# A change to a kernel

A Trainium2 kernel in raw Bass. Each change is traced through the code before it is run; then its result is given, and at the end why.

## The inputs

From the reference program:

~~~python
kernel_name = 'mk_gps_d1_gnn_r32_6e814c'
~~~

The reference program's inputs, by name, type and shape:

~~~text
x: float32 [3125, 256]
src: int32 [50000]
dst: int32 [50000]
L0_gnn_W: float32 [8, 256, 256]
L0_gnn_att_src: float32 [8, 256]
L0_gnn_att_dst: float32 [8, 256]
L0_gnn_bias_gat: float32 [8, 256]
L0_gnn_gate_weights: float32 [8]
L0_gnn_ln_gamma: float32 [256]
L0_gnn_ln_beta: float32 [256]
L0_gnn_Wo: float32 [256, 256]
L0_gnn_bo: float32 [256]
L0_mix_w_norm1: float32 [256]
L0_mix_w_qkv: float32 [256, 768]
L0_mix_w_out: float32 [256, 256]
L0_mix_b_out: float32 [256]
L0_mix_w_norm2: float32 [256]
L0_ffn_gate_w: float32 [256, 16]
L0_ffn_gate_b: float32 [16]
L0_ffn_w1: float32 [16, 256, 512]
L0_ffn_b1: float32 [16, 512]
L0_ffn_w2: float32 [16, 512, 256]
L0_ffn_b2: float32 [16, 256]
L0_ffn_gamma: float32 [256]
L0_ffn_beta: float32 [256]
~~~

## The kernel

This version passes the check below. Parts that the changes do not touch are left out, as marked.

~~~python
from contextlib import ExitStack
import concourse.bass as bass
from concourse import mybir
P = 128
N, D, H = 3125, 256, 8
KD = D // P
NT = -(-N // P)
NP = NT * P
LAST = N - (NT - 1) * P
NE = 50000
CHUNKS = -(-NE // P)
DW = P // H
WINDOWS = -(-N // DW)
STEPS = CHUNKS + WINDOWS - 1
G, HG = 16, 8
GROUPS = -(-STEPS // G)
SJ = -(-(GROUPS * G) // P)
SP_ = SJ * P
ONE, AS = D, D + 1
# ... lines 20 to 27 left out
HD = D // QH
E, F, FK = 16, 512, 512 // P
# ... lines 30 to 37 stand in the diff
I32, U32 = mybir.dt.int32, mybir.dt.uint32
ALU = mybir.AluOpType
ACT = mybir.ActivationFunctionType
AX = mybir.AxisListType
ds = bass.ds
class Count:
    def __init__(self, sem, n=1, base=0):
        self.sem, self.n, self.base = sem, n, base
    def at(self, t, k=None):
        return self.base + t * self.n + (self.n if k is None else k)
    def again(self, tiles):
        return Count(self.sem, self.n, self.at(tiles - 1))
    def then(self, tiles, n=1):
        return Count(self.sem, n, self.at(tiles - 1))
def wait(eng, count, t, k=None):
    v = count.at(t, k)
    if not isinstance(v, int) or v > 0:
        eng.wait_ge(count.sem, v)
def pipeline(eng, n, stages, U=2, extra=2, between=None):
    L = max(lag for lag, _ in stages)
    start = L + extra
    turns = (n - start) // U
    for tau in range(start):
        for lag, stage in stages:
            if 0 <= tau - lag < n:
                t = tau - lag
                stage(t, t % U, t // U)
    if between:
        between()
    with eng.Fori(0, turns) as i:
        for u in range(U):
            for lag, stage in stages:
                t = start + u - lag
                stage(i * U + t, t % U, i + t // U)
    for tau in range(start + turns * U, n + L):
        for lag, stage in stages:
            if 0 <= tau - lag < n:
                t = tau - lag
                stage(t, t % U, t // U)
def tile(T, t, lo, hi):
    return T[:, t, lo:hi] if isinstance(t, int) else T[:, ds(t, 1), lo:hi].rearrange("p t f -> p (t f)")
def col(T, t, n=1):
    return T[:, t * n:t * n + n] if isinstance(t, int) else T[:, ds(t * n, n)]
def row(T, t):
    return T[t * P:(t + 1) * P, :] if isinstance(t, int) else T[ds(t * P, P), :]
def at_row(ap):
    return bass.IndirectOffsetOnAxis(ap=ap, axis=0)
class Line:
    def __init__(self, sem):
        self.sem, self.n = sem, 0
    def on(self, eng):
        self.eng = eng
        return self
    def do(self, ins):
        ins.then_inc(self.sem, 1)
        self.n += 1
        self.eng.wait_ge(self.sem, self.n)
class Loads:
    def __init__(self, sem):
        self.sem, self.n = sem, 0
    def expect(self, n):
        self.n += n
    def wait(self, eng, but=0):
        eng.wait_ge(self.sem, 16 * (self.n - but))
def build(nc, a, out):
    with ExitStack() as top:
        def dram(name, shape, dt=F32):
            return nc.dram_tensor(name, shape, dt, kind="Internal").ap()
        def sb(name, shape, dt=F32, ctx=top):
            return ctx.enter_context(nc.sbuf_tensor(name, shape, dt))
        def ps(ctx, name, shape=(P, 512)):
            return ctx.enter_context(nc.psum_tensor(name, list(shape), F32))
        def sem(name):
# ... lines 111 to 120 stand in the diff
        o += 16 + SJ
        tile_win, dst_no = cst[:, o:o + 2 * NT].rearrange("p (j t) -> p j t", t=NT), cst[:, o + 2 * NT:o + 2 * NT + 1]
# ... lines 123 to 125 left out
        from_end, part_row = cst[:, o:o + E], cst[:, o + E:o + 2 * E]
        o += 2 * E
        minus, same_head = cst[:, o:o + P], cst[:, o + P:o + 2 * P]
# ... lines 129 to 141 stand in the diff
        qT = qT_x2.rearrange("p (k n) -> p k n", k=KD)
# ... lines 143 to 153 left out
        consts = Loads(sem("consts_loaded"))
        moves = Loads(sem("sp_moved"))
        s_gate = sem("s_gate")
# ... lines 157 to 166 left out
        with ExitStack() as ctx:
# ... lines 168 to 222 left out
            with nc.Block() as block:
                @block.sync
                def _(sp):
                    sp.dma_start(cst[:, :], a["cst"][:, :]).then_inc(consts.sem, 16)
# ... lines 227 to 236 left out
                    def store(t, c, r):
                        wait(sp, a_sb, t)
                        sp.sem_inc(s_gate, 1)
                        wait(sp, copied, t)
                        sp.sem_inc(s_gate, 1)
                        sp.dma_start(row(node_rows, t), tile(xna, t, 0, RW)).then_inc(moves.sem, 16)
# ... lines 243 to 375 left out
                def _(dve):
                    line = v_chain.on(dve)
                    dve.memset(eps[:, 0:1], LN_EPS)
                    dve.memset(eps[:, 1:2], RMS_EPS)
                    dve.memset(eps[:, 2:3], 0.0)
# ... lines 381 to 387 stand in the diff
                    dve.wait_ge(ends_ps, 2)
                    for j in range(SJ):
                        line.do(dve.tensor_scalar(junk[:, :], pE[:, 0:C1], step_no[:, j:j + 1], None, ALU.is_lt, ALU.add, accum_out=cs[:, 0, j:j + 1]))
# ... lines 391 to 523 left out
            after = sb("after", [P, P], ctx=ctx)
# ... lines 525 to 542 left out
            has = sb("has", [P, SJ, DW], ctx=ctx)
            mm_ = sb("mm", [P, SJ, P], ctx=ctx)
# ... lines 545 to 572 left out
            lm_in, chain_ps, share, rs_ps = qk_sb.then(NT), a_sb.then(NT, 2), Count(sem("share"), 2), kv_done.then(NT)
# ... lines 574 to 937 left out
                    def store(i):
                        def stage(g):
                            k = 2 * g + i
                            for q in range(PARTS):
                                wait(sp, acced, g, i * HG + (q + 1) * HP)
                                sp.dma_start(agg_rows[k * HG + q * HP:k * HG + (q + 1) * HP, :, :].rearrange("s p f -> p s f"),
                                             acc[:, k % VA, q * HP:(q + 1) * HP, 0:D]).then_inc(s_agg[k % VA], 16)
                        return stage
# ... lines 946 to 967 left out
        y_all = sb("y_all", [P, NT, D], ctx=node_ctx)
        al = sb("al", [P, 2, NT, H], ctx=node_ctx)
        with ExitStack() as ctx:
# ... lines 971 to 977 left out
            md_win = dram("md_win", (2 * P * DW, 2 * H))
# ... lines 979 to 989 stand in the diff
            AG = sb("AG", [P, 2, H, D], ctx=ctx)
# ... lines 991 to 994 left out
            gtb = sb("gtb", [P, E], ctx=ctx)
# ... lines 996 to 1007 stand in the diff
            yt = sb("yt", [P, 2, D], ctx=ctx)
            yT = sb("yT", [P, 2, KD, P], ctx=ctx)
            pA = [ps(ctx, f"pa{i}") for i in range(4)]
            pW, pG, pX, pY = ps(ctx, "pW_"), ps(ctx, "pG_"), ps(ctx, "pX_"), ps(ctx, "pY_")
            consts.expect(4 + KD)
            s_AG, s_xo = [sem(f"s_AG{c}") for c in range(2)], [sem(f"s_xo{c}") for c in range(2)]
            lr_in, own_in, agg_in, aT_ps = Count(sem("lr_in")), Count(sem("own_in")), Count(sem("agg_in")), Count(sem("aT_ps"), 4)
            aT_a, aT_v, w_ps = Count(sem("aT_a"), 2), Count(sem("aT_v"), 2), Count(sem("w_ps"))
            nT_ps, nT_sb, g_ps, yT_ps, yT_sb = (Count(sem(n)) for n in ("nT_ps", "nT_sb", "g_ps", "yT_ps", "yT_sb"))
            s_scat = [sem(f"s_scat{c}") for c in range(2)]
            xt = sb("xt", [P, 2, D], ctx=ctx)
# ... lines 1019 to 1025 stand in the diff
            y_sum, y_mom, y_std, y_inv, y_out = y_norm = norm_counts("y")
            def clear(eng, half):
                eng.wait_ge(zero_in, 3)
# ... lines 1029 to 1035 stand in the diff
                    sp.dma_start(wn2[:, :], a["mix_w_norm2"].partition_broadcast(P)).then_inc(consts.sem, 16)
                    sp.wait_ge(s_mdw, 32)
# ... lines 1038 to 1040 left out
                    sp.dma_start(mdg[:, :, :, :], md_win[0:NP, :].rearrange("(t p) (i h) -> p t i h", p=P, h=H)).then_inc(moves.sem, 16)
                    moves.expect(1)
                    for k in range(KD):
                        sp.dma_start(W[:, k, :, :], a["W"][:, k * P:(k + 1) * P, :].rearrange("h p d -> p h d")).then_inc(consts.sem, 16)
# ... lines 1045 to 1071 stand in the diff
                        wait(pool, agg_in, t - 2)
                        pool.sem_inc(s_gate, 1)
                        pool.tensor_copy(lr[:, c:c + 1], col(last_row, t)).then_inc(lr_in.sem, 1)
                        wait(pool, lr_in, t)
                        pool.sem_inc(s_gate, 1)
                        pool.indirect_dma_start(AG[:, c, :, :].rearrange("p h f -> p (h f)"), None,
                                                agg_rows.rearrange("s (d h) f -> (s d) (h f)", h=H), at_row(lr[:, c:c + 1])).then_inc(s_AG[c], 16)
                    def with_bias(t, c, r):
# ... lines 1080 to 1082 left out
                    def with_x(t, c, r):
# ... lines 1084 to 1090 left out
                        pool.sem_inc(s_gate, 1)
                        pool.tensor_tensor(tile(x2, t, 0, D), tile(x2, t, 0, D), hw[:, c, :], ALU.add).then_inc(x_sum.sem, 1)
                        wait(pool, x_sum, t, 3)
                        pool.sem_inc(s_gate, 1)
                        pool.tensor_tensor(tile(x2, t, 0, D), tile(x2, t, 0, D), xt[:, c, :], ALU.add).then_inc(x_sum.sem, 1)
# ... lines 1096 to 1118 stand in the diff
                    act.wait_ge(al_in, 1)
                    act.activation(es[:, 2:4, :, :], es[:, 2:4, :, :], ACT.Exp).then_inc(al_ex, 1)
                    act.wait_ge(al_done, 1)
                    def scaled(t, c, r):
# ... lines 1123 to 1129 left out
                    def own_rows(t, c, r):
# ... lines 1131 to 1141 left out
                    def root(i, counts):
                        def stage(t, c, r):
                            wait(act, counts[1], t)
                            act.activation(st[:, c, i, 7:8], st[:, c, i, 7:8], ACT.Sqrt, bias=eps[:, 0:1]).then_inc(counts[2].sem, 1)
                        return stage
# ... lines 1147 to 1150 left out
                    def copy_y(t, c, r):
# ... lines 1152 to 1154 left out
                    def keep_y(t, c, r):
                        wait(act, y_out, t)
                        act.sem_inc(s_gate, 1)
                        act.activation(tile(y_all, t, 0, D), yt[:, c, :], ACT.Copy).then_inc(y_kept.sem, 1)
                    def move_y(t, c, r):
                        wait(act, y_kept, t)
# ... lines 1161 to 1174 stand in the diff
                    consts.wait(pe)
# ... lines 1176 to 1228 left out
                def _(dve):
                    def neighbours(lo, hi):
                        def stage(t, c, r):
                            if lo == 0:
                                dve.wait_ge(s_AG[c], (r + 1) * 16)
                                wait(dve, own_in, t)
                            for h in range(lo, hi):
                                ins = dve.scalar_tensor_tensor(out=own[:, c, h, :], in0=AG[:, c, h, :], scalar=al[:, 0, t, h:h + 1] if isinstance(t, int) else al[:, 0, ds(t, 1), h:h + 1].rearrange("p t h -> p (t h)"),
                                                               in1=own[:, c, h, :], op0=ALU.mult, op1=ALU.add)
                            if hi == H:
                                ins.then_inc(agg_in.sem, 1)
                        return stage
# ... lines 1241 to 1272 left out
                    def normalise(i, counts):
                        def stage(t, c, r):
                            wait(dve, counts[3], t)
                            if i:
                                wait(dve, yT_ps, t - 2)
                                wait(dve, y_kept, t - 2)
                            dve.tensor_scalar(yt[:, c, :] if i else res[:, c, :], source(i, t, c), st[:, c, i, 6:7], st[:, c, i, 7:8],
                                              ALU.subtract, ALU.mult).then_inc(counts[4].sem, 1)
                        return stage
                    def logits(t, c, r):
                        wait(dve, lg_ps, t)
                        wait(dve, rank_ps, t - 2)
                        dve.tensor_tensor(lgt[:, c, 0, :], pY[:, D:D + E], gtb[:, :], ALU.add).then_inc(lg_in.sem, 1)
                    def top(i):
# ... lines 1287 to 1293 stand in the diff
                                wait(dve, pick_kept, t - 2)
                            wait(dve, picked, t, i)
                            if step == 0:
                                ins = dve.tensor_reduce(value(k), lgt[:, c, k, :], AX.X, ALU.max)
# ... lines 1298 to 1306 stand in the diff
                                wait(dve, rank_ps, t - 1)
                                ins = dve.tensor_tensor(both[:, c, :], one_hot(0), one_hot(1), ALU.add)
                            ins.then_inc(picked.sem, 1)
                        return stage
                    def place(i):
                        def stage(t, c, r):
                            wait(dve, placed, t, i)
                            if i == 0:
                                wait(dve, rank_ps, t)
                                wait(dve, placed, t - 1)
                                ins = dve.tensor_tensor(tk[:, c, 1, :], pY[:, D + E:D + 2 * E], used[:, :], ALU.add)
                            elif i == 1:
                                ins = dve.tensor_tensor(used[:, :], pY[:, D + 2 * E:D + 3 * E], used[:, :], ALU.add)
                            elif i == 2:
                                ins = dve.tensor_tensor(prod2[:, c, :, :], tk[:, c, 1, :].unsqueeze(1).to_broadcast([P, 2, E]),
                                                        pick[:, c, 0:2 * E].rearrange("p (k e) -> p k e", k=2), ALU.mult)
                            elif i == 3:
                                ins = dve.tensor_reduce(pick[:, c, 2 * E:2 * E + 2], prod2[:, c, :, :], AX.X, ALU.add)
                            else:
                                if not isinstance(r, int) or r > 0:
                                    dve.wait_ge(s_scat[c], r * 32)
                                if isinstance(t, int) and t == NT - 1:
                                    ins = dve.scalar_tensor_tensor(out=slot_x[:, c, :], in0=pick[:, c, 2 * E:2 * E + 2], scalar=is_node, in1=spare_row, op0=ALU.mult, op1=ALU.add)
                                else:
# ... lines 1331 to 1336 stand in the diff
                    dve.reciprocal(ms[:, :], ms[:, :]).then_inc(scale_in, 1)
# ... lines 1338 to 1351 left out
                    PICK, L = [(7, top(i)) for i in range(10)], [(8, place(i)) for i in range(5)]
# ... lines 1353 to 1359 stand in the diff
                    dve.sem_inc(free_in, 1)
                    line.do(dve.tensor_tensor(te[:, 0, :], used[:, :], part_row, ALU.subtract))
                    line.do(dve.tensor_scalar(ti[:, :], te[:, 0, :], float(P - 1), None, ALU.add))
                    line.do(dve.tensor_scalar(ti[:, :], ti[:, :], 7, None, ALU.arith_shift_right))
                    line.do(dve.tensor_copy(te[:, 0, :], ti[:, :]))
                    line.do(dve.tensor_tensor_scan(te[:, 1, :], ones[:, 0:E], te[:, 0, :], 0.0, ALU.mult, ALU.add))
# ... lines 1366 to 1381 stand in the diff
        w2 = sb("w2", [P, E, FK, D], ctx=experts_ctx)
# ... lines 1383 to 1386 left out
        def load_weights(eng, e):
            eng.dma_start(w1[:, e, :, :], a["ffn_w1"][e, :, :].rearrange("(k p) f -> p k f", p=P)).then_inc(s_w[e % WS], 16)
            eng.dma_start(w2[:, e, :, :], a["ffn_w2"][e, :, :].rearrange("(k p) f -> p k f", p=P)).then_inc(s_w[e % WS], 16)
# ... lines 1390 to 1414 stand in the diff
                return eng.value_load(expert_of[0:1, j:j + 1] if isinstance(j, int) else expert_of[0:1, ds(j, 1)], min_val=0, max_val=E - 1)
# ... lines 1416 to 1431 stand in the diff
                    load_weights(sp, 0)
                    sp.dma_start(b1[:, :, :], a["ffn_b1"][:, :, :]).then_inc(consts.sem, 16)
# ... lines 1434 to 1446 left out
                    sp.dma_start(gb[:, :], a["ffn_gamma"].partition_broadcast(P)).then_inc(consts.sem, 16)
# ... lines 1448 to 1454 stand in the diff
                    sp.wait_ge(s_out, 16 * NT)
# ... lines 1456 to 1470 stand in the diff
                        e = expert(act, j)
                        wait(act, he_ps, j)
                        wait(act, ye_ps, j - 2)
                        act.sem_inc(s_gate, 1)
                        for f in range(FK):
# ... lines 1476 to 1499 stand in the diff
                        wait(pe, xeT_sb, j)
# ... lines 1501 to 1515 left out
                def _(dve):
# ... lines 1517 to 1520 left out
                    def take_w1(j, c, r):
# ... lines 1522 to 1526 left out
                    def add_b2(j, c, r):
                        if isinstance(j, int) and j == 0:
                            dve.wait_ge(b2_in, b2_from + 16)
                        e = expert(dve, j)
                        wait(dve, ye_ps, j)
# ... lines 1532 to 1591 stand in the diff
    p = np.arange(P)
    same_step = (p[:, None] // DW == np.arange(HG)[None, :]).repeat(H, axis=1)
    same_window = p[:, None] % (P // DW) == p[None, :] // DW
    window_in_tile = (np.arange(2)[None, :, None] * P + p[:, None, None]) // (P // DW) == np.arange(NT)[None, None, :]
    window_in_tile = window_in_tile.reshape(P, 2 * NT)
    parts = [np.eye(P), p[:, None] < p[None, :], np.ones((P, P)), same_window, np.tile(np.arange(16), (P, 1)),
# ... lines 1598 to 1605 stand in the diff
    g = {k: np.asarray(v) for k, v in inputs.items()}
    x = np.zeros((NP, D), g["x"].dtype)
# ... lines 1608 to 1621 left out
    a["tile_no"] = np.arange(TILES, dtype=np.float32).reshape(1, -1)
# ... lines 1623 to 1635 left out
~~~

## The check

Each version is built for the chip and then run in the instruction-level simulator with its race detector on. The run must end, and the outputs must be finite and agree with the reference within bounds. A version can fail by a data race, a semaphore race, a deadlock, NaN or inf, wrong values, a read of memory that it has not written, or a refusal by the build. The simulator fills memory that was never written with NaN and refuses most reads of bytes that still belong to an earlier tile.

## Change 1, to the kernel above

~~~diff
--- before.py
+++ after.py
@@ -30,8 +30,8 @@
 TILES = (2 * N + E * (P - 1)) // P
 SLOTS = TILES * P
 PART = NP + P
-REC = 2 * E + 5
-XW = D + 4
+REC = 2 * E + 4
+XW = D + 5
 SPARE = E * PART
 LN_EPS, RMS_EPS, ATT_EPS = 1e-5, 1e-6, 1e-6
 F32 = mybir.dt.float32
@@ -111,10 +111,10 @@
             return top.enter_context(nc.semaphore(name))
         node_rows = dram("node_rows", (NP, RW))
         ad_rows = dram("ad_rows", (NP, H))
-        v_rows = dram("v_rows", (NP + P, D))
-        xs_rows = dram("xs_rows", (SPARE + 3 * P, XW))
+        g_rows = dram("g_rows", (2 * NP + 2 * E * P, D))
+        xs_rows = dram("xs_rows", (SPARE + (E + 2) * P, XW))
         agg_rows = dram("agg_rows", (GROUPS * G, P, D))
-        cst = sb("cst", [P, 4 * P + 16 + SJ + 2 * NT + 1 + HG * H + 2 * E + 2 * P + G + 4 + NT + 1])
+        cst = sb("cst", [P, 4 * P + 16 + SJ + 2 * NT + 1 + HG * H + 2 * E + 2 * P + G + 4 + 2 * NT + 2 * E])
         ident, tri, ones, same_win = (cst[:, i * P:(i + 1) * P] for i in range(4))
         o = 4 * P
         iota16, step_no = cst[:, o:o + 16], cst[:, o + 16:o + 16 + SJ]
@@ -129,13 +129,11 @@
         o += 2 * P
         own_step, slot_code = cst[:, o:o + G], cst[:, o + G:o + G + 1]
         is_node, spare_row = cst[:, o + G + 1:o + G + 2], cst[:, o + G + 2:o + G + 4]
-        tok_no = cst[:, o + G + 4:o + G + 5 + NT]
+        place_no, fill_no = cst[:, o + G + 4:o + G + 4 + 2 * NT], cst[:, o + G + 4 + 2 * NT:o + G + 4 + 2 * NT + 2 * E]
         eps = sb("eps", [P, 3])
         last_row = sb("last_row", [P, NT], U32)
         last_step = sb("last_step", [P, 2], U32)
-        tok = sb("tok", [P, NT + 1], U32)
         used = sb("used", [P, E])
-        e_code = sb("e_code", [P, TILES])
         expert_of = sb("expert_of", [1, TILES], I32)
         row_of = sb("row_of", [1, TILES], I32)
         qT_x2 = sb("qT_x2", [P, NT * D])
@@ -381,7 +379,6 @@
                     line.do(dve.memset(vv[:, :, :, P:P + 1], 1.0))
                     consts.wait(dve)
                     line.do(dve.tensor_scalar(end_i[:, :], end_i[:, :], 4, None, ALU.arith_shift_right))
-                    line.do(dve.tensor_copy(tok[:, :], tok_no))
                     line.do(dve.tensor_scalar(ends[:, 0, :], end_i[:, :], -1.0, float(WINDOWS - 1), ALU.mult, ALU.add))
                     dve.tensor_tensor(ends[:, 1, :], ends[:, 0, :], ends[:, 2, :], ALU.add).then_inc(end_ready, 1)
                     line.do(dve.tensor_scalar(cs[:, 5, :], step_no, -1.0, None, ALU.add))
@@ -979,11 +976,12 @@
             s_mdw, al_in, al_ex, al_done, scale_in = sem("s_mdw"), sem("al_in"), sem("al_ex"), sem("al_done"), sem("scale_in")
             lr = sb("lr", [P, 2], U32, ctx)
             ti = sb("ti", [P, E], I32, ctx)
-            tj = sb("tj", [P, 2, TILES, E], ctx=ctx)
-            tv = sb("tv", [P, 4, TILES], ctx=ctx)
-            jn = sb("jn", [P, TILES], ctx=ctx)
+            tj = sb("tj", [1, 2, TILES, E], ctx=ctx)
+            tv = sb("tv", [1, 4, TILES], ctx=ctx)
+            jn = sb("jn", [1, TILES], ctx=ctx)
             free_row = sb("free_row", [1, E], I32, ctx)
-            fill_row = sb("fill_row", [P, XW], ctx=ctx)
+            zero = sb("zero", [P, D], ctx=ctx)
+            fill_tail = sb("fill_tail", [P, 2 * E, XW - D], ctx=ctx)
             te = sb("te", [P, 3, E], ctx=ctx)
             free_in, zero_in = sem("free_in"), sem("zero_in")
             cleared = sem("b2_in")
@@ -996,12 +994,12 @@
             xg = sb("xg", [P, 2, D], ctx=ctx)
             lgt = sb("lgt", [P, 2, 2, E], ctx=ctx)
             tk = sb("tk", [P, 2, 2, E], ctx=ctx)
-            last = sb("last_equal", [P, 2], ctx=ctx)
+            last = sb("last_equal", [P, 2, 2], ctx=ctx)
             both = sb("both", [P, 2, E], ctx=ctx)
             pick = sb("pick", [P, 2, REC], ctx=ctx)
             prod2 = sb("prod2", [P, 2, 2, E], ctx=ctx)
             slot_x = sb("slot_x", [P, 2, 2], U32, ctx)
-            ysc = sb("ysc", [P, 2, XW], ctx=ctx)
+            ysc = sb("ysc", [P, 2, 2, XW], ctx=ctx)
             res = sb("res", [P, 2, D], ctx=ctx)
             st = sb("st", [P, 2, 2, 8], ctx=ctx)
             nT = sb("nT", [P, 2, KD, P], ctx=ctx)
@@ -1019,7 +1017,8 @@
             hw_in = Count(sem("hw_in"))
             s_xt, x_sum = [sem(f"s_xt{c}") for c in range(2)], Count(sem("x_sum"), 4)
             picked, rank_ps, placed, pick_kept, y_moved = Count(sem("picked"), 10), Count(sem("rank_ps")), Count(sem("placed"), 5), Count(sem("pick_kept")), Count(sem("y_moved"))
-            lg_ps, lg_in, xg_in, xo_in, y_kept, tok_in = (Count(sem(n)) for n in ("lg_ps", "lg_in", "xg_in", "xo_in", "y_kept", "tok_in"))
+            lg_ps, lg_in, xg_in, xo_in, y_kept = (Count(sem(n)) for n in ("lg_ps", "lg_in", "xg_in", "xo_in", "y_kept"))
+            tail_in = Count(sem("tail_in"))
             def norm_counts(name):
                 return [Count(sem(name + "_sum")), Count(sem(name + "_mom"), 2), Count(sem(name + "_std")), Count(sem(name + "_inv")), Count(sem(name + "_out"))]
             r_sum, r_mom, r_std, r_inv, r_out = r_norm = norm_counts("res")
@@ -1029,7 +1028,8 @@
                 eng.wait_ge(free_in, 1)
                 for e in range(half, E, 3):
                     first = eng.value_load(free_row[0:1, e:e + 1], min_val=0, max_val=E * PART - P)
-                    eng.dma_start(xs_rows[ds(first, P), :], fill_row[:, :]).then_inc(s_scat[0] if half == 2 else cleared, 16)
+                    eng.dma_start(xs_rows[ds(first, P), 0:D], zero[:, :]).then_inc(s_scat[0] if half == 2 else cleared, 16)
+                    eng.dma_start(xs_rows[ds(first, P), D:XW], fill_tail[:, e, :]).then_inc(s_scat[0] if half == 2 else cleared, 16)
             with nc.Block() as block:
                 @block.sync
                 def _(sp):
@@ -1045,27 +1045,25 @@
                     sp.dma_start(betb[:, :], a["ffn_beta"].partition_broadcast(P)).then_inc(consts.sem, 16)
                     sp.dma_start(gtw[:, :, :], a["ffn_gate_w"].rearrange("(k p) n -> p k n", p=P)).then_inc(consts.sem, 16)
                     sp.dma_start(gtb[:, :], a["ffn_gate_b"].partition_broadcast(P)).then_inc(consts.sem, 16)
-                    sp.dma_start(jn[:, :], a["tile_no"][0, :].partition_broadcast(P)).then_inc(consts.sem, 16)
-                    def store(t, c, r):
-                        wait(sp, y_kept, t)
-                        sp.dma_start(row(v_rows, t), tile(y_all, t, 0, D)).then_inc(s_xo[c], 16)
+                    sp.dma_start(jn[:, :], a["tile_no"][:, :]).then_inc(consts.sem, 16)
                     def load_x(t, c, r):
                         wait(sp, x_sum, t - 2)
                         sp.dma_start(xt[:, c, :], row(a["x"], t)).then_inc(s_xt[c], 16)
                     for c in range(NT // HX):
                         sp.dma_start(x2[:, c * HX:(c + 1) * HX, :], mix_rows[c * HX * P:(c + 1) * HX * P, :].rearrange("(t p) f -> p t f", p=P)).then_inc(s_hx[min(c, 1)], 16)
-                    pipeline(sp, NT, [(0, load_x), (7, store)])
+                    pipeline(sp, NT, [(0, load_x)])
                     clear(sp, 0)
-                    sp.dma_start(xs_rows[SPARE:SPARE + P, :], fill_row[:, :]).then_inc(cleared, 16)
-                    sp.dma_start(v_rows[NP:NP + P, :], fill_row[:, 0:D]).then_inc(cleared, 16)
-                    for c in range(2):
-                        sp.wait_ge(s_xo[c], 16 * len(range(c, NT, 2)))
-                    sp.wait_ge(cleared, 16 * (E - len(range(2, E, 3)) + 2))
+                    spare = xs_rows[SPARE:SPARE + E * P, :].rearrange("(i p) f -> p i f", p=P)
+                    sp.dma_start(spare[:, :, 0:D], zero[:, :].unsqueeze(1).to_broadcast([P, E, D])).then_inc(cleared, 16)
+                    sp.dma_start(spare[:, :, D:XW], fill_tail[:, E:2 * E, :]).then_inc(cleared, 16)
+                    sp.wait_ge(cleared, 32 * (E - len(range(2, E, 3)) + 1))
                 @block.gpsimd
                 def _(pool):
-                    pool.memset(fill_row[:, 0:D], 0.0).then_inc(zero_in, 1)
-                    pool.memset(fill_row[:, D + 1:XW], 0.0).then_inc(zero_in, 1)
-                    pool.tensor_copy(fill_row[:, D:D + 1].bitcast(U32), tok[:, NT:NT + 1]).then_inc(zero_in, 1)
+                    pool.memset(zero[:, :], 0.0).then_inc(zero_in, 1)
+                    pool.memset(fill_tail[:, :, 1:XW - D], 0.0).then_inc(zero_in, 1)
+                    pool.tensor_copy(fill_tail[:, :, 0].bitcast(U32), fill_no).then_inc(zero_in, 1)
+                    pool.memset(ysc[:, :, 0, D + 1:D + 2], 1.0)
+                    pool.memset(ysc[:, :, 1, D + 1:D + 2], 0.0)
                     for j in range(2):
                         pool.indirect_dma_start(mdw[:, j, :], None, md_rows.rearrange("(s d) m -> s (d m)", d=DW), at_row(last_step[:, j:j + 1])).then_inc(s_mdw, 16)
                     def gather(t, c, r):
@@ -1096,23 +1094,18 @@
                     def with_beta(t, c, r):
                         wait(pool, y_out, t)
                         pool.tensor_tensor(tile(x2, t, 0, D), tile(x2, t, 0, D), betb[:, :], ALU.add).then_inc(xo_in.sem, 1)
-                    def with_token(t, c, r):
-                        if not isinstance(r, int) or r > 0:
-                            pool.wait_ge(s_scat[c], r * 32)
-                        pool.sem_inc(s_gate, 1)
-                        pool.tensor_copy(ysc[:, c, D:D + 1].bitcast(U32), col(tok, t)).then_inc(tok_in.sem, 1)
                     def scatter(t, c, r):
                         wait(pool, placed, t)
                         wait(pool, y_moved, t)
+                        wait(pool, tail_in, t)
                         wait(pool, pick_kept, t)
-                        wait(pool, tok_in, t)
                         pool.sem_inc(s_gate, 1)
                         for k in range(2):
-                            pool.indirect_dma_start(xs_rows[:, :], at_row(slot_x[:, c, k:k + 1]), ysc[:, c, :], None).then_inc(s_scat[c], 16)
-                    pipeline(pool, NT, [(0, gather), (2, with_x), (3, with_bias), (6, with_beta), (7, with_token), (8, scatter)])
+                            pool.indirect_dma_start(xs_rows[:, :], at_row(slot_x[:, c, k:k + 1]), ysc[:, c, k, :], None).then_inc(s_scat[c], 16)
+                    pipeline(pool, NT, [(0, gather), (2, with_x), (3, with_bias), (6, with_beta), (9, scatter)])
                     clear(pool, 2)
                     for c in range(2):
-                        pool.wait_ge(s_scat[c], 32 * len(range(c, NT, 2)) + (1 - c) * 16 * len(range(2, E, 3)))
+                        pool.wait_ge(s_scat[c], 32 * len(range(c, NT, 2)) + (1 - c) * 32 * len(range(2, E, 3)))
                 @block.scalar
                 def _(act):
                     act.activation(ms[:, :], ms[:, :], ACT.Sqrt, bias=eps[:, 1:2]).then_inc(rms_in, 1)
@@ -1161,14 +1154,17 @@
                         if not isinstance(r, int) or r > 0:
                             act.wait_ge(s_scat[c], r * 32)
                         act.sem_inc(s_gate, 1)
-                        act.activation(ysc[:, c, 0:D], tile(y_all, t, 0, D), ACT.Copy).then_inc(y_moved.sem, 1)
-                    def keep_pick(t, c, r):
+                        for k in range(2):
+                            ins = act.activation(ysc[:, c, k, 0:D], tile(y_all, t, 0, D), ACT.Copy)
+                        ins.then_inc(y_moved.sem, 1)
+                    def keep_values(t, c, r):
                         wait(act, picked, t)
                         if not isinstance(r, int) or r > 0:
                             act.wait_ge(s_scat[c], r * 32)
                         act.sem_inc(s_gate, 1)
-                        act.activation(ysc[:, c, D + 1:XW], pick[:, c, 2 * E + 2:REC], ACT.Copy).then_inc(pick_kept.sem, 1)
-                    pipeline(act, NT, [(8, keep_pick), (4, root(0, r_norm)), (5, root(1, y_norm)), (2, copy_a), (4, copy_n), (5, keep_y), (5, copy_y), (2, scaled), (0, own_rows), (7, move_y)])
+                        act.activation(ysc[:, c, :, D + 2:D + 4], pick[:, c, 2 * E + 2:REC].unsqueeze(1).to_broadcast([P, 2, 2]), ACT.Copy)
+                        act.activation(ysc[:, c, :, D + 4], pick[:, c, 2 * E + 2:2 * E + 3].to_broadcast([P, 2]), ACT.Copy, scale=-1.0).then_inc(pick_kept.sem, 1)
+                    pipeline(act, NT, [(8, keep_values), (4, root(0, r_norm)), (5, root(1, y_norm)), (2, copy_a), (4, copy_n), (5, keep_y), (5, copy_y), (2, scaled), (0, own_rows), (8, move_y)])
                     clear(act, 1)
                 @block.tensor
                 def _(pe):
@@ -1287,7 +1283,6 @@
                         def stage(t, c, r):
                             one_hot = lambda k: pick[:, c, k * E:(k + 1) * E]
                             value = lambda k: pick[:, c, 2 * E + 2 + k:2 * E + 3 + k]
-                            last_of = lambda k: last[:, c:c + 1] if k else pick[:, c, REC - 1:REC]
                             k, step = divmod(i, 5)
                             if i == 0:
                                 wait(dve, lg_in, t)
@@ -1298,9 +1293,9 @@
                             elif step == 1:
                                 ins = dve.scalar_tensor_tensor(out=tk[:, c, 0, :], in0=lgt[:, c, k, :], scalar=value(k), in1=from_end, op0=ALU.is_equal, op1=ALU.mult)
                             elif step == 2:
-                                ins = dve.tensor_reduce(last_of(k), tk[:, c, 0, :], AX.X, ALU.max)
+                                ins = dve.tensor_reduce(last[:, c, k:k + 1], tk[:, c, 0, :], AX.X, ALU.max)
                             elif step == 3:
-                                ins = dve.tensor_scalar(one_hot(k), from_end, last_of(k), None, ALU.is_equal)
+                                ins = dve.tensor_scalar(one_hot(k), from_end, last[:, c, k:k + 1], None, ALU.is_equal)
                             elif k == 0:
                                 ins = dve.scalar_tensor_tensor(out=lgt[:, c, 1, :], in0=one_hot(0), scalar=-3e38, in1=lgt[:, c, 0, :], op0=ALU.mult, op1=ALU.add)
                             else:
@@ -1331,6 +1326,10 @@
                                     ins = dve.tensor_scalar(slot_x[:, c, :], pick[:, c, 2 * E:2 * E + 2], 0.0, None, ALU.add)
                             ins.then_inc(placed.sem, 1)
                         return stage
+                    def own_place(t, c, r):
+                        if not isinstance(r, int) or r > 0:
+                            dve.wait_ge(s_scat[c], r * 32)
+                        dve.tensor_scalar(ysc[:, c, :, D].bitcast(U32), col(place_no, t, 2), 0.0, None, ALU.add).then_inc(tail_in.sem, 1)
                     line = v_chain.on(dve)
                     line.do(dve.tensor_copy(used[:, :], part_row))
                     dve.wait_ge(rms_in, 1)
@@ -1353,7 +1352,7 @@
                     pipeline(dve, NT, [(4, residual), (5, node_out), (4, stats(0, r_norm)), (6, logits), L[0], (5, stats(1, y_norm)), L[1], PICK[0],
                                        (4, moments(0, r_norm)), L[2], (5, moments(1, y_norm)), PICK[1], (1, neighbours(0, 1)), PICK[2], (1, neighbours(1, 2)), L[3],
                                        (4, inverse(0, r_norm)), PICK[3], (5, inverse(1, y_norm)), (1, neighbours(2, 3)), (4, normalise(0, r_norm)), PICK[4],
-                                       (5, normalise(1, y_norm)), L[4], (2, copy_a), PICK[5], (1, neighbours(3, 4)), PICK[6], (1, neighbours(4, 5)), PICK[7],
+                                       (5, normalise(1, y_norm)), L[4], (2, copy_a), (8, own_place), PICK[5], (1, neighbours(3, 4)), PICK[6], (1, neighbours(4, 5)), PICK[7],
                                        (1, neighbours(5, 6)), PICK[8], (1, neighbours(6, 7)), PICK[9], (1, neighbours(7, H))])
                     wait(dve, placed, NT - 1)
                     line.do(dve.tensor_copy(free_row[:, :], used[0:1, :]))
@@ -1366,16 +1365,14 @@
                     line.do(dve.tensor_tensor(te[:, 2, :], te[:, 1, :], te[:, 0, :], ALU.subtract))
                     line.do(dve.tensor_scalar(te[:, 2, :], te[:, 2, :], float(P), None, ALU.mult))
                     line.do(dve.tensor_tensor(te[:, 2, :], te[:, 2, :], part_row, ALU.subtract))
-                    line.do(dve.tensor_tensor(tj[:, 0, :, :], te[:, 1, :].unsqueeze(1).to_broadcast([P, TILES, E]), jn[:, :].unsqueeze(2).to_broadcast([P, TILES, E]), ALU.is_le))
-                    line.do(dve.tensor_tensor(tj[:, 1, :, :], tj[:, 0, :, :], te[:, 0, :].unsqueeze(1).to_broadcast([P, TILES, E]), ALU.mult))
+                    line.do(dve.tensor_tensor(tj[:, 0, :, :], te[0:1, 1, :].unsqueeze(1).to_broadcast([1, TILES, E]), jn[:, :].unsqueeze(2).to_broadcast([1, TILES, E]), ALU.is_le))
+                    line.do(dve.tensor_tensor(tj[:, 1, :, :], tj[:, 0, :, :], te[0:1, 0, :].unsqueeze(1).to_broadcast([1, TILES, E]), ALU.mult))
                     line.do(dve.tensor_reduce(tv[:, 0:2, :], tj[:, :, :, :], AX.X, ALU.add))
-                    line.do(dve.tensor_scalar(expert_of[:, :], tv[0:1, 0, :], float(E - 1), None, ALU.min))
+                    line.do(dve.tensor_scalar(expert_of[:, :], tv[:, 0, :], float(E - 1), None, ALU.min))
                     line.do(dve.tensor_tensor(tv[:, 1, :], jn[:, :], tv[:, 1, :], ALU.subtract))
-                    line.do(dve.tensor_scalar(tv[:, 2, :], tv[:, 0, :], float(E), float(P), ALU.is_lt, ALU.mult))
-                    line.do(dve.tensor_tensor(tv[:, 1, :], tv[:, 1, :], tv[:, 2, :], ALU.mult))
+                    line.do(dve.tensor_scalar(tv[:, 1, :], tv[:, 1, :], float(P), None, ALU.mult))
                     line.do(dve.tensor_scalar(tv[:, 3, :], tv[:, 0, :], float(PART), None, ALU.mult))
-                    line.do(dve.tensor_tensor(row_of[:, :], tv[0:1, 1, :], tv[0:1, 3, :], ALU.add))
-                    line.do(dve.tensor_scalar(e_code[:, :], tv[:, 0, :], -1.0, float(E), ALU.mult, ALU.add))
+                    line.do(dve.tensor_tensor(row_of[:, :], tv[:, 1, :], tv[:, 3, :], ALU.add))
         node_ctx.close()
         experts_ctx = ExitStack()
         w1 = sb("w1", [P, E, KD, F], ctx=experts_ctx)
@@ -1390,25 +1387,24 @@
         with ExitStack() as ctx:
             U = 6
             S3 = 3
-            TS = 6
-            xe = sb("xe", [P, S3, XW], ctx=ctx)
+            XS = 6
+            xe = sb("xe", [P, XS, XW], ctx=ctx)
             xeT = sb("xeT", [P, 2, KD, P], ctx=ctx)
             w1e = sb("w1e", [P, S3, KD, F], ctx=ctx)
             hT = sb("hT", [P, 2, FK, P], ctx=ctx)
             ye = sb("ye", [P, 2, D], ctx=ctx)
             yw = sb("yw", [P, 2, D], ctx=ctx)
-            tail = sb("tail", [P, TS, XW - D], ctx=ctx)
-            wt = sb("wt", [P, TS, 4], ctx=ctx)
+            wt = sb("wt", [P, XS, 4], ctx=ctx)
             pX = [ps(ctx, f"pXe{c}") for c in range(2)]
             pH = [ps(ctx, f"pHe{c}") for c in range(2)]
             pY = [ps(ctx, f"pYe{c}") for c in range(2)]
-            s_xe = [sem(f"s_xe{c}") for c in range(S3)]
+            s_xe = [sem(f"s_xe{c}") for c in range(XS)]
             s_ye = [sem(f"s_ye{c}") for c in range(2)]
             w_ready = sem("w_ready")
             xeT_ps, xeT_sb = xT_ps.again(NT), xT_sb.again(NT)
             w1_in, he_ps = Count(sem("w1_in")), Count(sem("he_ps"))
             he_sb, ye_ps, ye_sb = (Count(sem(n)) for n in ("he_sb", "ye_ps", "ye_sb"))
-            tail_in, share_ex, wt_in, yw_in = lg_in.again(NT), r_std.again(NT), picked.then(NT, 4), r_inv.again(NT)
+            own_y, yw_in, share_ex, wt_in = xg_in.again(NT), r_inv.again(NT), r_std.again(NT), picked.then(NT, 2)
             def nth(c, r, slots):
                 return r * (U // slots) + c // slots
             def expert(eng, j):
@@ -1416,16 +1412,16 @@
             def of_expert(T, e, k):
                 return T[:, ds(e, 1), k, :].rearrange("p e n -> p (e n)")
             VG = 5
-            v = w1[:, :, :, :].rearrange("p e k f -> p (e k f)")[:, 0:NT * D].rearrange("p (t f) -> p t f", f=D)
+            g = w1[:, :, :, :].rearrange("p e k f -> p (e k f)")[:, 0:NT * 2 * D].rearrange("p (t k f) -> p t k f", k=2, f=D)
             o = w2[:, :, :, :].rearrange("p e k f -> p (e k f)")[:, 0:NT * D].rearrange("p (t f) -> p t f", f=D)
             sf = sb("sf", [P, NT, 8], ctx=ctx)
             gb = sb("gb", [P, D], ctx=ctx)
             s_v = [sem(f"s_v{i}") for i in range(NT // VG)]
             consts.expect(2)
             b2_in = s_xo[0]
-            b2_from = 16 * len(range(0, NT, 2))
+            b2_from = 0
             s_out = sem("s_out")
-            v_sum, v_mom, v_sd, v_inv, o_half, o_in = (c.again(NT) for c in (r_sum, y_sum, y_std, y_inv, r_out, y_out))
+            v_in, v_sum, v_mom, v_sd, v_inv, o_half, o_in = (c.again(NT) for c in (lg_in, r_sum, y_sum, y_std, y_inv, r_out, y_out))
             with nc.Block() as block:
                 @block.sync
                 def _(sp):
@@ -1448,7 +1444,7 @@
                     for c in range(2):
                         sp.wait_ge(s_ye[c], 16 * (TILES // 2))
                     for t in range(NT):
-                        sp.dma_start(v[:, t, :], row(v_rows, t)).then_inc(s_v[t // VG], 16)
+                        sp.dma_start(g[:, t, :, :], g_rows[0:2 * NP, :].rearrange("(k t p) f -> t p k f", k=2, p=P)[t, :, :, :]).then_inc(s_v[t // VG], 16)
                     for t in range(NT):
                         wait(sp, o_in, t)
                         sp.dma_start(row(out, t), o[:, t, :]).then_inc(s_out, 16)
@@ -1456,15 +1452,17 @@
                 @block.scalar
                 def _(act):
                     def load(j, c, r):
-                        wait(act, xeT_ps, j - S3)
-                        wait(act, tail_in, j - S3)
-                        first = act.value_load(row_of[0:1, j:j + 1] if isinstance(j, int) else row_of[0:1, ds(j, 1)], min_val=0, max_val=SPARE)
-                        act.dma_start(xe[:, c % S3, :], xs_rows[ds(first, P), :]).then_inc(s_xe[c % S3], 16)
+                        wait(act, xeT_ps, j - XS)
+                        if not isinstance(j, int) or j >= XS:
+                            act.wait_ge(s_ye[c % 2], nth(c, r, 2) * 16 - 32)
+                        act.sem_inc(s_gate, 1)
+                        first = act.value_load(row_of[0:1, j:j + 1] if isinstance(j, int) else row_of[0:1, ds(j, 1)], min_val=0, max_val=SPARE + E * P - P)
+                        act.dma_start(xe[:, c, :], xs_rows[ds(first, P), :]).then_inc(s_xe[c], 16)
                     def second_share(j, c, r):
-                        wait(act, tail_in, j)
-                        wait(act, wt_in, j - TS)
+                        act.wait_ge(s_xe[c], (nth(c, r, XS) + 1) * 16)
+                        wait(act, yw_in, j - XS)
                         act.sem_inc(s_gate, 1)
-                        act.activation(wt[:, c, 0:1], tail[:, c, 1:2], ACT.Exp, scale=-1.0, bias=tail[:, c, 2:3]).then_inc(share_ex.sem, 1)
+                        act.activation(wt[:, c, 0:2], xe[:, c, D + 2:D + 4], ACT.Exp, bias=xe[:, c, D + 4:XW], accum_out=wt[:, c, 2:3]).then_inc(share_ex.sem, 1)
                     def relu(j, c, r):
                         if isinstance(j, int) and j == 0:
                             consts.wait(act, 1)
@@ -1476,24 +1474,17 @@
                             ins = act.activation(hT[:, c % 2, f, :], pH[c % 2][:, f * P:(f + 1) * P], ACT.Relu,
                                                  bias=b1[:, ds(e, 1), f:f + 1].rearrange("p e f -> p (e f)"))
                         ins.then_inc(he_sb.sem, 1)
-                    def weighted(j, c, r):
-                        wait(act, ye_sb, j)
-                        wait(act, wt_in, j)
-                        if not isinstance(j, int) or j >= 2:
-                            act.wait_ge(s_ye[c % 2], nth(c, r, 2) * 16)
-                        act.sem_inc(s_gate, 1)
-                        act.activation(yw[:, c % 2, :], ye[:, c % 2, :], ACT.Copy, scale=wt[:, c, 3:4]).then_inc(yw_in.sem, 1)
-                    pipeline(act, TILES, [(0, load), (2, second_share), (2, relu), (3, weighted)], U, S3)
-                    for g in range(NT // VG):
-                        wait(act, v_mom, (g + 1) * VG - 1)
-                        act.activation(sf[:, g * VG:(g + 1) * VG, 7], sf[:, g * VG:(g + 1) * VG, 7], ACT.Sqrt, bias=eps[:, 0:1]).then_inc(v_sd.sem, 1)
+                    pipeline(act, TILES, [(0, load), (2, relu), (1, second_share)], U, S3)
+                    for i in range(NT // VG):
+                        wait(act, v_mom, (i + 1) * VG - 1)
+                        act.activation(sf[:, i * VG:(i + 1) * VG, 7], sf[:, i * VG:(i + 1) * VG, 7], ACT.Sqrt, bias=eps[:, 0:1]).then_inc(v_sd.sem, 1)
                 @block.tensor
                 def _(pe):
                     def turn(j, c, r):
-                        pe.wait_ge(s_xe[c % S3], (nth(c, r, S3) + 1) * 16)
+                        pe.wait_ge(s_xe[c], (nth(c, r, XS) + 1) * 16)
                         wait(pe, xeT_sb, j - 2)
                         for k in range(KD):
-                            mm = pe.transpose(pX[c % 2][:, k * P:(k + 1) * P], xe[:, c % S3, k * P:(k + 1) * P], ident)
+                            mm = pe.transpose(pX[c % 2][:, k * P:(k + 1) * P], xe[:, c, k * P:(k + 1) * P], ident)
                         mm.then_inc(xeT_ps.sem, 1)
                     def hidden(j, c, r):
                         wait(pe, w1_in, j)
@@ -1532,60 +1523,58 @@
                         wait(dve, yw_in, j - 2)
                         dve.sem_inc(s_gate, 1)
                         dve.tensor_tensor(ye[:, c % 2, :], pY[c % 2][:, 0:D], b2[:, ds(e, 1), :].rearrange("p e n -> p (e n)"), ALU.add).then_inc(ye_sb.sem, 1)
-                    def share_sum(j, c, r):
+                    def share_inverse(j, c, r):
                         wait(dve, share_ex, j)
-                        dve.tensor_scalar(wt[:, c, 1:2], wt[:, c, 0:1], 1.0, None, ALU.add).then_inc(wt_in.sem, 1)
-                    def own_share(j, c, r):
-                        code = e_code[:, j:j + 1] if isinstance(j, int) else e_code[:, ds(j, 1)]
-                        dve.scalar_tensor_tensor(out=wt[:, c, 2:3], in0=tail[:, c, 3:4], scalar=code, in1=wt[:, c, 0:1], op0=ALU.is_equal, op1=ALU.max).then_inc(wt_in.sem, 1)
-                    def share_inverse(j, c, r):
+                        dve.reciprocal(wt[:, c, 2:3], wt[:, c, 2:3]).then_inc(wt_in.sem, 1)
+                    def share(j, c, r):
                         wait(dve, wt_in, j, 1)
                         dve.sem_inc(s_gate, 1)
-                        dve.reciprocal(wt[:, c, 1:2], wt[:, c, 1:2]).then_inc(wt_in.sem, 1)
-                    def weight(j, c, r):
-                        wait(dve, wt_in, j, 3)
+                        dve.scalar_tensor_tensor(out=wt[:, c, 3:4], in0=wt[:, c, 1:2], scalar=xe[:, c, D + 1:D + 2], in1=wt[:, c, 2:3], op0=ALU.max, op1=ALU.mult).then_inc(wt_in.sem, 1)
+                    def weighted(j, c, r):
+                        wait(dve, ye_sb, j)
+                        wait(dve, own_y, j)
+                        wait(dve, wt_in, j)
+                        if not isinstance(j, int) or j >= 2:
+                            dve.wait_ge(s_ye[c % 2], nth(c, r, 2) * 16)
                         dve.sem_inc(s_gate, 1)
-                        dve.tensor_tensor(wt[:, c, 3:4], wt[:, c, 1:2], wt[:, c, 2:3], ALU.mult).then_inc(wt_in.sem, 1)
-                    pipeline(dve, TILES, [(2, share_sum), (2, own_share), (1, copy_x), (2, share_inverse), (0, take_w1), (2, weight), (3, add_b2)], U, S3)
+                        dve.scalar_tensor_tensor(out=yw[:, c % 2, :], in0=ye[:, c % 2, :], scalar=wt[:, c, 3:4], in1=xe[:, c, 0:D], op0=ALU.mult, op1=ALU.add).then_inc(yw_in.sem, 1)
+                    pipeline(dve, TILES, [(1, share_inverse), (1, copy_x), (1, share), (3, add_b2), (0, take_w1), (3, weighted)], U, S3)
                     consts.wait(dve)
                     wait(dve, xo_in, NT - 1)
-                    for g in range(NT // VG + 1):
-                        if g < NT // VG:
-                            dve.wait_ge(s_v[g], 16 * VG)
-                            for t in range(g * VG, (g + 1) * VG):
-                                dve.bn_stats(sf[:, t, 0:6], v[:, t, :]).then_inc(v_sum.sem, 1)
-                        if g:
-                            wait(dve, v_sd, g - 1)
-                            s = slice((g - 1) * VG, g * VG)
+                    for i in range(NT // VG + 1):
+                        if i < NT // VG:
+                            for t in range(i * VG, (i + 1) * VG):
+                                wait(dve, v_in, t)
+                                dve.bn_stats(sf[:, t, 0:6], g[:, t, 0, :]).then_inc(v_sum.sem, 1)
+                        if i:
+                            s = slice((i - 1) * VG, i * VG)
+                            wait(dve, v_sd, i - 1)
                             dve.reciprocal(sf[:, s, 7], sf[:, s, 7]).then_inc(v_inv.sem, 1)
                             for t in range(s.start, s.stop):
-                                wait(dve, v_mom, t)
-                                dve.scalar_tensor_tensor(out=o[:, t, :], in0=v[:, t, :], scalar=sf[:, t, 6:7], in1=gb[:, :], op0=ALU.subtract, op1=ALU.mult).then_inc(o_half.sem, 1)
-                        if g < NT // VG:
-                            for t in range(g * VG, (g + 1) * VG):
+                                dve.scalar_tensor_tensor(out=o[:, t, :], in0=g[:, t, 0, :], scalar=sf[:, t, 6:7], in1=gb[:, :], op0=ALU.subtract, op1=ALU.mult).then_inc(o_half.sem, 1)
+                        if i < NT // VG:
+                            for t in range(i * VG, (i + 1) * VG):
                                 wait(dve, v_sum, t)
                                 dve.bn_aggr(sf[:, t, 6:8], sf[:, t, 0:6]).then_inc(v_mom.sem, 1)
-                        if g:
-                            wait(dve, v_inv, g - 1)
+                        if i:
+                            wait(dve, v_inv, i - 1)
                             for t in range(s.start, s.stop):
                                 wait(dve, o_half, t)
                                 dve.scalar_tensor_tensor(out=o[:, t, :], in0=o[:, t, :], scalar=sf[:, t, 7:8], in1=tile(x2, t, 0, D), op0=ALU.mult, op1=ALU.add).then_inc(o_in.sem, 1)
                 @block.gpsimd
                 def _(pool):
-                    def keep_tail(j, c, r):
-                        pool.wait_ge(s_xe[c % S3], (nth(c, r, S3) + 1) * 16)
-                        wait(pool, wt_in, j - TS)
+                    def with_own(j, c, r):
+                        wait(pool, xeT_ps, j)
                         pool.sem_inc(s_gate, 1)
-                        pool.tensor_copy(tail[:, c, :].bitcast(U32), xe[:, c % S3, D:XW].bitcast(U32)).then_inc(tail_in.sem, 1)
-                    def add_to_token(j, c, r):
-                        if not isinstance(j, int) or j > 0:
-                            pool.wait_ge(s_ye[(c + 1) % 2], nth(c + 1, r, 2) * 16)
+                        pool.tensor_scalar(xe[:, c, 0:D], xe[:, c, 0:D], xe[:, c, D + 1:D + 2], None, ALU.mult).then_inc(own_y.sem, 1)
+                    def to_token(j, c, r):
                         wait(pool, yw_in, j)
                         pool.sem_inc(s_gate, 1)
-                        pool.indirect_dma_start(v_rows[:, :], at_row(tail[:, c, 0:1].bitcast(U32)), yw[:, c % 2, :], None, compute_op=ALU.add).then_inc(s_ye[c % 2], 16)
-                    pipeline(pool, TILES, [(1, keep_tail), (3, add_to_token)], U, S3)
-                    for c in range(2):
-                        pool.wait_ge(s_ye[c], 16 * (TILES // 2))
+                        pool.indirect_dma_start(g_rows[:, :], at_row(xe[:, c, D:D + 1].bitcast(U32)), yw[:, c % 2, :], None).then_inc(s_ye[c % 2], 16)
+                    pipeline(pool, TILES, [(1, with_own), (3, to_token)], U, S3)
+                    for t in range(NT):
+                        pool.wait_ge(s_v[t // VG], 16 * VG)
+                        pool.tensor_tensor(g[:, t, 0, :], g[:, t, 0, :], g[:, t, 1, :], ALU.add).then_inc(v_in.sem, 1)
         experts_ctx.close()
 def constants():
     import numpy as np
@@ -1598,8 +1587,8 @@
              p[:, None] + P * np.arange(SJ)[None, :], window_in_tile, (p % DW)[:, None], same_step,
              np.tile(E - np.arange(E), (P, 1)), np.tile(PART * np.arange(E), (P, 1)),
              -np.eye(P), p[:, None] % H == p[None, :] % H, p[:, None] // H == np.arange(G)[None, :], (p // H + 1 + 2 * DW)[:, None],
-             (p < LAST)[:, None], np.where(p[:, None] < LAST, 0, SPARE + P + p[:, None] + P * np.arange(2)[None, :]),
-             p[:, None] + P * np.arange(NT + 1)[None, :]]
+             (p < LAST)[:, None], np.where(p[:, None] < LAST, 0, SPARE + E * P + p[:, None] + P * np.arange(2)[None, :]),
+             (p[:, None, None] + P * np.arange(NT)[None, :, None] + NP * np.arange(2)[None, None, :]).reshape(P, 2 * NT), 2 * NP + p[:, None] + P * np.arange(2 * E)[None, :]]
     return np.concatenate([np.asarray(x, np.float32) for x in parts], axis=1)
 def lay_out(inputs):
     import numpy as np
~~~

### Trace

1. Hunks in order.
- Constants: `REC` 36, `XW` 261.
- DRAM: `v_rows` becomes `g_rows` (2*3200 + 32*128 = 10496 rows); `xs_rows` has E+2 spare blocks.
- `cst` carries `place_no` (50 columns) and `fill_no` (32); `tok` and `e_code` go.
- Node block tiles: `tj`, `tv`, `jn` on one partition; `zero` and `fill_tail` replace `fill_row`; `last` and `ysc` get a k axis; `tail_in` replaces `tok_in`.
- `clear` issues two DMAs per expert; SP loses `store` and writes 16 spare blocks.
- Pool: new memsets, scatter at lag 9, per-k sources. Act: `move_y`, `keep_values`. DVE: `last`, `own_place`, tile tables.
- Expert block: `xe` has 6 slots, `tail` goes, counters are reassigned, the share arithmetic changes, Pool gets `with_own` and `to_token`, and the final loop sums two halves `g`.
- `constants()` supplies the new columns and moves `spare_row`.

2. Constants. Width 2*25 + 32 = 82 replaces 26. `place_no` is p + 128t + 3200k, flattened (t, k), so `col(place_no, t, 2)` yields the two rows of one token. `fill_no` runs from 6400 to 6400 + 127 + 31*128 = 10495, the last row of `g_rows`. The spare slots reach SPARE + 18*128 - 1, the last row of `xs_rows`. Indices close.

3. Clear counts. `range(2,16,3)` has 5 entries, so `s_scat[0]` ends at 32*13 + 32*5, as the last wait asks. Halves 0 and 1 have 6 + 5 = 11 experts at 32 each, plus two spare DMAs at 16: 384 = 32*(16-5+1). The three `zero_in` increments still match `eng.wait_ge(zero_in, 3)`.

4. Do the two `ysc` memsets without an increment race with the scatter DMA? They precede `gather(0)`, where Pool copies into `lr` and waits on `lr_in`. The Trainium skill's GPSIMD page says that each core finishes its share of an instruction before the next and that completion needs all eight cores. Completion of that later copy therefore covers the memsets. The scatter comes after it. Closed.

5. Writers of `ysc`: columns 0:D by `move_y`, D by `own_place`, D+1 by the memsets, D+2:D+4 and D+4 by `keep_values`. Each rewritten column waits for `s_scat[c] >= r*32`, and scatter waits `placed`, `y_moved`, `tail_in`, `pick_kept`. All 261 columns have a writer.

6. Does scatter at lag 9 lock the ring? DVE at turn t+8 needs scatter(t-2), on Pool at turn t+7. Before it Pool runs `gather(t+7)`, needing `agg_in(t+5)` from DVE turn t+6, and `with_beta(t+1)`, needing `y_out(t+1)` from DVE turn t+6. `y_moved(t-2)` is act turn t+6, whose printed waits reach DVE turn t+6 at most. No cycle appears; the bodies of `with_x` and `with_bias` are partly left out.

7. Tile tables. TILES = 8282 // 128 = 64. At least ceil(6250/128) = 49 tiles are used, so a spare index is at most 63 - 49 = 14 and its row SPARE + 14*128 stays under the `value_load` bound SPARE + 15*128. Each spare block has its own `fill_no`, so destinations do not repeat.

8. `load` reuses slot c after six tiles. At j = 6 the wait is 3*16 - 32 = 16, which means `to_token(0)` landed; in general it asks for (j//2 - 2)*16, which covers tile j-6 of that parity. Can tile j-4 fill the count early? `weighted` for j-4 waits `nth*16`, all earlier DMAs of the parity, so one DMA per semaphore is in flight. For j = 63, 31*16 - 32 = 464, the 29 tiles 1 to 57. Closed.

9. Expert stages. `with_own` waits `xeT_ps`, so the transposes have read `xe` before Pool overwrites it. `weighted` waits `ye_sb`, `own_y` and both `wt_in`. At turn tau, DVE's `share_inverse(tau-1)` needs act's `second_share(tau-1)`, behind `relu(tau-2)`, whose printed inputs come from DVE turns tau-1 and tau-2. Values: Exp gives 1 and exp(v1-v0), with their sum; max with flag 1 or 0 selects the first or second share. Padding gives 0.5, finite. These close on the printed lines.

10. SBUF growth is about 3 KiB per block; with declarations left out, no full total can be formed. Nothing printed shows a refusal.

11. Who writes `g_rows` before the final load? Its only writer is `to_token`: `pool.indirect_dma_start(g_rows[:, :], at_row(xe[:, c, D:D+1].bitcast(U32)), yw[...])`. The reader takes all of `g_rows[0:2 * NP, :]`. For each of rows 0 to 6399, some processed `xe` row must carry that number.

12. Take t = 24. LAST = 3125 - 24*128 = 53. For p >= 53, `is_node` is 0 and the slot becomes `spare_row` = SPARE + 16*128 + p + 128k. Their records, holding places 3072+p and 6272+p, land in the last two blocks of `xs_rows`.

13. Does any expert tile load those two blocks? Spare tiles start at SPARE and step 128; by step 7 the last possible one ends at SPARE + 15*128. Even the `value_load` bound ends at SPARE + 16*128, where those blocks begin. They are never loaded. Padding records carry places of 6400 and above. Hence `g_rows` rows 3125 to 3199 and 6325 to 6399, 75 in each half, have no writer.

14. Did the old version cover them? `store` wrote every row of `row(v_rows, t)` for all 25 tiles, padding included, before the adds. That store is removed, and no printed line initialises `g_rows`, a name this change introduces.

15. The read is certain: at t = 24, `sp.dma_start(g[:, t, :, :], g_rows[0:2 * NP, :]...)` fetches all 128 partitions, then Pool adds the halves, `bn_stats` reads them and `row(out, t)` is stored from every partition. Partitions 53 to 127 hold never-written bytes, NaN under the check, on every schedule.

16. Weighing: the queues, counts and slot reuse hold on the printed lines. The certain fault is the final gather reading 150 DRAM rows that no instruction wrote. It is met at the load of tile 24, with NaN following in the Pool sum and in the padded output rows. The forecast is failure by a read of unwritten memory; the same fault could be reported as NaN.

Verdict before the run: it reads memory that it has not written, or goes out of bounds (chance of passing: 13 in 100).

### Result

The version produced NaN or inf.

~~~text
NonfiniteError: g_rows has 38400 nan elements, 58.59375%
~~~

## Trying a fix

Steps 11 to 15 found it. In the message 38400 is 150 rows of `D` = 256, and 58.59375% is 150 of the 256 rows that tile 24 fetches. The repair writes rows 3125 to 3199 and 6325 to 6399 once, before the experts; SP already holds a finished `zero`.

~~~diff
--- before.py
+++ after.py
@@ -1057,5 +1057,7 @@
                     sp.dma_start(spare[:, :, 0:D], zero[:, :].unsqueeze(1).to_broadcast([P, E, D])).then_inc(cleared, 16)
                     sp.dma_start(spare[:, :, D:XW], fill_tail[:, E:2 * E, :]).then_inc(cleared, 16)
-                    sp.wait_ge(cleared, 32 * (E - len(range(2, E, 3)) + 1))
+                    for k in range(2):
+                        sp.dma_start(g_rows[k * NP + N:(k + 1) * NP, :], zero[0:NP - N, :]).then_inc(cleared, 16)
+                    sp.wait_ge(cleared, 32 * (E - len(range(2, E, 3)) + 2))
                 @block.gpsimd
                 def _(pool):
~~~

Both padding ranges become zero, and their 32 increments raise SP's final count from 384 to 416. `clear(sp, 0)` has already waited for `zero_in`, and the wait ends before the expert block writes other `g_rows` rows. Zero rows give a zero variance, which `eps` keeps finite. No space is added. The risk left is a wrong value or a race after tile 24's load that the first fault hid; the printed counts of the last loop close. Chance of passing: 81 in 100.

The patched version passed the check.

The pass confirms that the 150 rows without a writer were the only fault that this check met, and that the count of 416 closes; the patched version was not run on a chip. The patch cures the fault: both padding ranges are written, and SP's wait ends before the final load. It keeps the change whole; the price is two small DMAs beside the spare fill, which SP's last wait now also covers. No other printed place needs the same mend.

## Why change 1 failed

The deciding rule comes from the check: `Internal` float32 DRAM that no instruction has written reads as NaN, so every row that a load fetches from it needs an earlier writer, padding included. Before the change, `store` gave the rows of `v_rows` that writer, and the adds came on top of it.

On a chip, likely only the checker objects: arbitrary bytes would reach only the padding rows of `out`, 3125 and above. That the caller drops them is not printed.

The trace in hindsight. The forecast of failure and its cause were right; the verdict named a read of unwritten memory, and the run reported it as NaN, the form that step 16 allowed. Steps 11 to 15 decided it, and the message's count bears them out. The run most likely stopped at the load, so the NaN that step 15 carries into the Pool sum and `bn_stats` was not seen. The patched version's pass settles the open doubts: in step 6, with `with_x` and `with_bias` partly left out, the ring does not lock, and in step 10, with no full space total, the build accepts the tiles. No second fault showed.

To carry over. When a scatter of plain writes replaces a full store followed by accumulation, list every row the later load reads and find its writer, padding rows of the last tile included, since records sent to a discarded area never come back.
